# A change to a kernel

A Trainium2 kernel in raw Bass. Each change is traced through the code before it is run; then its result is given, and at the end why.

## The inputs

From the reference program:

~~~python
kernel_name = 'mk_adaln_d1_jaxref_r4_92e646'
~~~

The reference program's inputs, by name, type and shape:

~~~text
L0_attn_x: float32 [4, 2048, 256]
L0_attn_log_tau: float32 [64]
L0_attn_log_dt: float32 []
L0_attn_mix: float32 [256, 64]
L0_attn_D: float32 [256]
L0_attn_norm1_w: float32 [256]
L0_attn_norm1_b: float32 [256]
L0_attn_norm2_w: float32 [256]
L0_attn_norm2_b: float32 [256]
L0_attn_fc1_w: float32 [1024, 256]
L0_attn_fc1_b: float32 [1024]
L0_attn_fc2_w: float32 [256, 1024]
L0_attn_fc2_b: float32 [256]
L0_ffn_weight: float32 [256, 256]
L0_ffn_aux_weight1: float32 [256, 256]
L0_ffn_aux_weight2: float32 [256, 256]
L0_ffn_bias: float32 [256]
L0_c: float32 [4, 256]
L0_wmod: float32 [256, 1536]
~~~

## The kernel

This version passes the check below. Parts that the changes do not touch are left out, as marked.

~~~python
from contextlib import ExitStack
import concourse.bass as bass
from concourse import mybir
F32 = mybir.dt.float32
F32R = mybir.dt.float32r
ALU = mybir.AluOpType
ACT = mybir.ActivationFunctionType
P = 128
BANK = 512
EPS = 1e-5
GATE_MIN = 0.25
LOG1P_TERMS = 9
FC2_LAG = 3
HID_RING = 4
SLOT_CHANS = 16
SLOTS = 2
def adaln_block(nc, x, log_tau, log_dt, mix, D, n1w, n1b, n2w, n2b, fc1_w, fc1_b, fc2_w, fc2_b,
                w0, w1, w2, fbias, cond, wmod, out):
    B, T, C = x.shape
    N = mix.shape[1]
    HID = fc1_w.shape[0]
    G = T // P
    KB = C // P
    MB = HID // P
    HALF = P // 2
    TILES = G * B
    NMOD = wmod.shape[1] // C
    MOD_BANKS = NMOD * C // BANK
    SA, CA, GA, SB, CB, GB, GAB2 = range(NMOD + 1)
    BANK_CHANS = BANK // TILES
    CONV_BANKS = C // BANK_CHANS
    assert N == HALF and B * C == 2 * BANK and KB == 2 and G % 4 == 0 and 2 * HALF == P
    top = slice(0, HALF)
    bot = slice(HALF, P)
    with ExitStack() as ctx:
        def tile(stack, name, shape, dt=F32, side="left"):
            return stack.enter_context(nc.sbuf_tensor(name, shape, dt, side=side))
        def sem(name):
            return ctx.enter_context(nc.semaphore(name))
# ... lines 40 to 45 left out
        ident = tile(ctx, "ident", [P, P])
        n2w_c = tile(ctx, "n2w_c", [P, KB])
        n2b_c = tile(ctx, "n2b_c", [P, KB])
        fc1b_c = tile(ctx, "fc1b_c", [P, MB])
        cb_c = tile(ctx, "cb_c", [P, KB, B])
        sb_c = tile(ctx, "sb_c", [P, KB, B])
        mhalf = tile(ctx, "mhalf", [P, B])
        bn = tile(ctx, "bn", [P, 2, B, 6])
        mv = tile(ctx, "mv", [P, 2, 3, B])
        ve = tile(ctx, "ve", [P, 2, B])
        rstd = tile(ctx, "rstd", [P, 2, 2, B])
        nmr = tile(ctx, "nmr", [P, 2, 2, B])
# ... lines 58 to 77 left out
        decay = tile(setup, "decay", [P, 3, P])
# ... lines 79 to 89 left out
        zh = tile(conv, "zh", [P, G, B, C])
        toep = tile(conv, "toep", [P, SLOTS, SLOT_CHANS, HALF])
        early = ExitStack()
        xa = tile(early, "xa", [P, 2, B, C], side="right")
        a_t = tile(early, "a_t", [P, B, C], side="right")
        sa_t = tile(early, "sa_t", [P, B, C], side="right")
        st = tile(early, "st", [P, 2, B, C], side="right")
        ym = tile(early, "ym", [P, B, C], side="right")
        mixw = tile(early, "mixw", [P, C], side="right")
        w_z = tile(early, "w_z", [P, P], side="right")
        e_y = tile(early, "e_y", [P, P], side="right")
        d_g = tile(early, "d_g", [HALF, P], side="right")
        early.close()
        fc1_hi = tile(ctx, "fc1_hi", [P, KB, HID], F32R, side="right")
        fc1_lo = tile(ctx, "fc1_lo", [P, KB, HID], F32R, side="right")
# ... lines 105 to 110 left out
        xr = tile(ctx, "xr", [P, 2, B, C])
# ... lines 112 to 124 left out
        ps = ctx.enter_context(nc.psum_tensor("ps", [P, 8, BANK], F32))
        acc, f1, tr, fo = (ps[:, 2 * i:2 * i + 2, :] for i in range(4))
        def by_batch(pair):
            return pair.rearrange("p a n -> p (a n)").rearrange("p (b c) -> p b c", c=C)
        mod_d = nc.dram_tensor("mod_d", (B, NMOD + 1, C), F32, kind="Internal").ap()
        toep_d = nc.dram_tensor("toep_d", (HALF, C, HALF), F32, kind="Internal").ap()
        x_g = x.rearrange("b (g p) c -> g p b c", p=P)
# ... lines 132 to 134 left out
        a_in, gates_in, mod_columns_in = sem("a_in"), sem("gates_in"), sem("mod_columns_in")
        x_in = [sem("x_in0"), sem("x_in1")]
# ... lines 137 to 142 left out
        decay_done, mix_tr, mix_step, wz_tr, wz_done, dg_done = (sem("decay_done"), sem("mix_tr"), sem("mix_step"),
                                                                 sem("wz_tr"), sem("wz_done"), sem("dg_done"))
        k_mm, k_step, k_ready = sem("k_mm"), sem("k_step"), sem("k_ready")
        f_step, f_ready, p_mm, p_done = sem("f_step"), sem("f_ready"), sem("p_mm"), sem("p_done")
        ffn_tr, ffn_trd, ffn_mm, m12_done, wf_done, wf_split = (sem("ffn_tr"), sem("ffn_trd"), sem("ffn_mm"), sem("m12_done"),
                                                                sem("wf_done"), sem("wf_split"))
        bn_done = [sem("bn_x"), sem("bn_h")]
        parts_done = [sem("parts_x"), sem("parts_h")]
        mv_done = [sem("mv_x"), sem("mv_h")]
        ve_done = [sem("ve_x"), sem("ve_h")]
        rstd_done = [sem("rstd_x"), sem("rstd_h")]
        nmr_done = [sem("nmr_x"), sem("nmr_h")]
        z_done, za_done, h_done, zh_done = sem("z_done"), sem("za_done"), sem("h_done"), sem("zh_done")
        z_mm, st_done, y_mul, y_mm, y_added = sem("z_mm"), sem("st_done"), sem("y_mul"), sem("y_mm"), sem("y_added")
        conv_mm, conv_added, p_added = sem("conv_mm"), sem("conv_added"), sem("p_added")
        wt_tr, wt_hi, wt_lo = sem("wt_tr"), sem("wt_hi"), sem("wt_lo")
        zn_done, zn_tr, gT_done, g_split = sem("zn_done"), sem("zn_tr"), sem("gT_done"), sem("g_split")
# ... lines 160 to 164 left out
        def live(k):
            return not isinstance(k, int) or 0 <= k < G
        def after(k):
            return not isinstance(k, int) or k >= 0
        def sweep(eng, step, first, last, full_from, full_to):
            for t in range(first, full_from):
                step(t, t % 2)
            with eng.Fori(full_from // 2, (full_to + 1) // 2) as pair:
                for par in range(2):
                    step(pair * 2 + par, par)
            for t in range(full_to + 1, last + 1):
                step(t, t % 2)
        STEPS = dict(first=-1, last=G + 1, full_from=2, full_to=G - 3)
        def group(t, k):
            return t[:, k, :, :] if isinstance(k, int) else t[:, bass.ds(k, 1), :, :].rearrange("p o b c -> p (o b) c")
        def dram_group(t, k):
            return t[k, :, :, :] if isinstance(k, int) else t[bass.ds(k, 1), :, :, :].rearrange("o p b c -> (o p) b c")
        def conv_chans(n):
            return slice(n * BANK_CHANS, (n + 1) * BANK_CHANS)
        def over_batches(t):
            return t.unsqueeze(1).to_broadcast([P, B, C])
        def column(v):
            return v.rearrange("(k p) -> p k", p=P)
        def spread(v, parts):
            return v.unsqueeze(0).to_broadcast([parts, v.shape[0]])
        POOL_TABLES = 14
        N_SP = LOG1P_TERMS + 9
        FC1_BANKS = KB * HID // BANK
        WEIGHT_BANKS = FC1_BANKS + MB * C // BANK
        block = ctx.enter_context(nc.Block())
        def weight_banks(fc1, fc2):
            banks = [fc1[:, k, q * BANK:(q + 1) * BANK] for k in range(KB) for q in range(HID // BANK)]
            return banks + [fc2[:, 2 * q:2 * q + 2, :].rearrange("p m c -> p (m c)") for q in range(MB // 2)]
        @block.sync
        def _(sp):
            def load_x(k, par):
                sp.dma_start(xa[:, par, :, :], dram_group(x_g, k)).then_inc(x_in[par], 16)
            sp.dma_start(wm[:, :, :], wmod.rearrange("(k p) n -> p k n", p=P)).then_inc(wmod_in, 16)
            load_x(0, 0)
            load_x(1, 1)
            sp.dma_start(n1w_t[:, :], spread(n1w, P)).then_inc(norm1_in, 16)
            sp.dma_start(n1b_t[:, :], spread(n1b, P)).then_inc(norm1_in, 16)
            for i, w in enumerate((w0, w1, w2)):
                sp.dma_start(wn[:, i, :, :], w.rearrange("(k p) n -> p k n", p=P)).then_inc(ffn_in, 16)
            sp.dma_start(fb_t[:, :], spread(fbias, P)).then_inc(columns_in, 16)
            sp.wait_ge(mod_rows, 1)
            sp.dma_start(mod_d, modr[:, :, :]).then_inc(mod_out, 16)
            sp.wait_ge(mod_out, 16)
            def rows(q, t, s):
                src = bass.AP(tensor=mod_d.tensor, offset=q * C, ap=[[0, P], [(NMOD + 1) * C, B], [1, C]])
                sp.dma_start(t[:, :, :], src).then_inc(s, 16)
# ... lines 216 to 219 left out
            with nc.allow_non_contiguous_dma(reason="a few hundred words, once"):
                for q, t in ((CB, cb_c), (SB, sb_c)):
                    for k in range(KB):
                        src = bass.AP(tensor=mod_d.tensor, offset=q * C + k * P, ap=[[1, P], [(NMOD + 1) * C, B]])
                        sp.dma_start(t[:, k, :], src).then_inc(mod_columns_in, 16)
            sp.wait_ge(k_ready, 1)
            for k in range(KB):
                row = kpad[:, k, :]
                src = bass.AP(tensor=row.tensor, offset=row.offset + HALF - 1, ap=[row.ap[0], [-1, HALF], [1, HALF]])
                sp.dma_start(toep_d[:, k * P:(k + 1) * P, :].rearrange("s c t -> c s t"), src).then_inc(k_out, 16)
            def step_x(k, par):
                sp.wait_ge(h_done, k - 1)
                load_x(k, par)
            def load_toep(slot):
                ring = slot % SLOTS
                for half in range(2):
                    src = toep_d[:, slot * SLOT_CHANS:(slot + 1) * SLOT_CHANS, :]
                    sp.dma_start(toep[half * HALF:(half + 1) * HALF, ring, :, :], src).then_inc(toep_in[ring], 16)
            for k in range(2, 4):
                step_x(k, k % 2)
            sp.wait_ge(k_out, 16 * KB)
            sp.wait_ge(wf_split, 1)
            sp.wait_ge(p_done, G // B)
            for slot in range(SLOTS):
                load_toep(slot)
            with sp.Fori(2, G // 2) as pair:
                for par in range(2):
                    step_x(pair * 2 + par, par)
            sp.wait_ge(y_added, G)
            for q in range(WEIGHT_BANKS):
                if q >= 2:
                    sp.wait_ge(wt_tr, q - 1)
                if q < FC1_BANKS:
                    k, m = q // (MB // 4), q % (MB // 4) * 4
# ... lines 254 to 263 left out
            def step(i, par):
                if live(i - 2):
                    sp.wait_ge(out_done, i - 1)
                    sp.dma_start(dram_group(out_g, i - 2), tb[:, :, :]).then_inc(stored, 16)
                if live(i):
                    if isinstance(i, int) and i == 0:
                        sp.wait_ge(conv_added, CONV_BANKS)
                    sp.dma_start(xr[:, par, :, :], dram_group(x_g, i)).then_inc(xr_in[par], 16)
# ... lines 272 to 274 left out
        def _(pool):
            steps = [0]
            def alone(ins):
                steps[0] += 1
                ins.then_inc(tables_set, 1)
                pool.wait_ge(tables_set, steps[0])
            def count(t, pattern, base):
                alone(pool.iota(t, pattern=pattern, base=base, channel_multiplier=0, allow_small_or_imprecise_dtypes=True))
            alone(pool.memset(ones[:, :], 1.0))
            pool.affine_select(out=ident[:, :], in_=ones[:, :], compare_op=ALU.is_equal, fill=0.0, base=0,
                               pattern=[[-1, P]], channel_multiplier=1).then_inc(ident_set, 1)
            pool.wait_ge(ident_set, 1)
            alone(pool.memset(mhalf[:, :], -0.5))
            count(times[:, 0, :], [[1, P]], 0)
            count(times[:, 3, 0:G], [[P, G]], 0)
            count(times[top, 1, :], [[-1, P]], P - 1)
# ... lines 291 to 297 left out
            alone(pool.memset(st[top, 0, :, :], 0.0))
            alone(pool.memset(gk[:, :, :], 0.0))
            assert steps[0] == POOL_TABLES
            def rsqrt(which, n, par):
                pool.wait_ge(ve_done[which], n)
                pool.tensor_tensor(rstd[:, which, par, :], ve[:, which, :], mhalf[:, :], ALU.pow) \
                    .then_inc(rstd_done[which], 1)
            def step(t, par):
                k = t + 1
                if live(k):
                    rsqrt(0, k + 1, 1 - par)
                if live(t):
                    rsqrt(1, t + 1, par)
                if live(k):
                    if isinstance(k, int) and k == 0:
                        pool.wait_ge(a_in, 32)
                    pool.wait_ge(z_done, k + 1)
                    pool.tensor_tensor(xa[:, 1 - par, :, :], xa[:, 1 - par, :, :], a_t[:, :, :], ALU.mult).then_inc(za_done, 1)
                    pool.wait_ge(za_done, k + 1)
                    pool.tensor_tensor(group(h, k), xa[:, 1 - par, :, :], sa_t[:, :, :], ALU.add).then_inc(h_done, 1)
            sweep(pool, step, **STEPS)
            pool.wait_ge(p_done, G // B)
            for n in range(CONV_BANKS):
                hc = h[:, :, :, conv_chans(n)]
                pool.wait_ge(conv_added, n + 1)
                pool.tensor_tensor(hc, hc, p_tab[:, :, conv_chans(n)].unsqueeze(2).to_broadcast([P, G, B, BANK_CHANS]),
                                   ALU.add).then_inc(p_added, 1)
            pool.wait_ge(gates_in, 48)
            def main(i, par):
                if live(i - 1):
                    pool.wait_ge(s2_done, i)
                    pool.wait_ge(xg_done, i)
                    pool.tensor_tensor(xr[:, 1 - par, :, :], s1[:, :, :], xr[:, 1 - par, :, :], ALU.add).then_inc(x2_done, 1)
                if live(i - 2):
                    pool.wait_ge(tanh_done, i - 1)
                    pool.tensor_tensor(tb[:, :, :], tb[:, :, :], gb_t[:, :, :], ALU.mult).then_inc(gated, 1)
                if live(i - 1):
                    rsqrt(1, G + i, 1 - par)
                if live(i + 1):
                    rsqrt(0, G + i + 2, 1 - par)
                if live(i):
                    if isinstance(i, int):
                        pool.wait_ge(xr_in[par], (i // 2 + 1) * 16)
                    elif par == 0:
                        pool.wait_ge(xr_in[0], i * 8 + 16)
                    else:
                        pool.wait_ge(xr_in[1], i * 8 + 8)
                    pool.tensor_tensor(xr[:, par, :, :], xr[:, par, :, :], gab2_t[:, :, :], ALU.add).then_inc(xg_done, 1)
            sweep(pool, main, **STEPS)
        @block.scalar
        def _(act):
# ... lines 349 to 377 left out
            act.wait_ge(ffn_mm, 1)
            act.copy(m12[:, :, :].rearrange("p k c -> p (k c)"), acc[:, 0, :]).then_inc(m12_done, 1)
            act.wait_ge(ffn_mm, 2)
            act.copy(wf[:, :, :].rearrange("p k c -> p (k c)"), acc[:, 1, :]).then_inc(wf_done, 1)
            for r in range(G // B):
                act.wait_ge(p_mm, r + 1)
                act.copy(p_tab[:, r * B:(r + 1) * B, :], by_batch((f1, fo)[r % 2])).then_inc(p_done, 1)
            def normed(out_of, in_of, which, par, done):
                for b in range(B):
                    last = act.activation(out_of[:, b, :], in_of[:, b, :], ACT.Identity,
                                          bias=nmr[:, which, par, b:b + 1], scale=rstd[:, which, par, b:b + 1])
                last.then_inc(done, 1)
            def step(t, par):
                if live(t - 1):
                    act.wait_ge(z_mm, t)
                    if after(t - 3):
                        act.wait_ge(y_mul, t - 2)
                    act.copy(st[bot, 1 - par, :, :], by_batch(acc)[bot, :, :])
                    act.copy(st[top, par, :, :], by_batch(acc)[top, :, :]).then_inc(st_done, 1)
                if live(t + 1):
                    act.wait_ge(nmr_done[0], t + 2)
                    normed(xa[:, 1 - par, :, :], xa[:, 1 - par, :, :], 0, 1 - par, z_done)
                if live(t):
                    if isinstance(t, int) and t == 0:
                        act.wait_ge(wz_done, 1)
                        act.wait_ge(dg_done, 1)
                        act.wait_ge(k_out, 16 * KB)
                        act.wait_ge(mod_out, 16)
                        act.wait_ge(wf_split, 1)
                        act.wait_ge(p_done, G // B)
                    act.wait_ge(nmr_done[1], t + 1)
                    normed(group(zh, t), group(h, t), 1, par, zh_done)
            sweep(act, step, **STEPS)
            act.wait_ge(y_added, G)
            for q, dst in enumerate(weight_banks(fc1_hi, fc2_hi)):
                act.wait_ge(wt_tr, q + 1)
                act.copy(dst, tr[:, q % 2, :]).then_inc(wt_hi, 1)
            act.wait_ge(conv_added, CONV_BANKS)
            def main(i, par):
                def gelu(m):
                    act.wait_ge(fc1_mm, i * MB + m + 1)
                    if m >= 2 or after(i - 1):
                        act.wait_ge(hid_split, i * MB + m - 1)
                    act.activation(gel[:, m % 2, :], f1[:, m % 2, :], ACT.Gelu, bias=fc1b_c[:, m:m + 1]).then_inc(gelu_done, 1)
                def channel_modulated(k):
                    for b in range(B):
                        last = act.activation(fT[:, k, b * P:(b + 1) * P], fo[:, k, b * P:(b + 1) * P], ACT.Identity,
                                              bias=sb_c[:, k, b:b + 1], scale=cb_c[:, k, b:b + 1])
                    last.then_inc(fT_done, 1)
# ... lines 427 to 432 left out
                    for m in range(1, 4):
                        gelu(m)
                if live(i - 1):
                    act.wait_ge(nmr_done[1], G + i)
                    normed(zf, xr[:, 1 - par, :, :], 1, 1 - par, zf_done)
                if live(i):
                    gelu(4)
                    gelu(5)
                if live(i + 1):
                    act.wait_ge(nmr_done[0], G + i + 2)
                    normed(zn, group(h, i + 1), 0, 1 - par, zn_done)
                if live(i):
                    gelu(6)
# ... lines 446 to 464 left out
        def _(v):
# ... lines 466 to 472 left out
            def chain(ins):
                done[0] += 1
                ins.then_inc(sp_step, 1)
                v.wait_ge(sp_step, done[0])
# ... lines 477 to 493 left out
            def mod(ins):
                steps[0] += 1
                ins.then_inc(mod_step, 1)
                v.wait_ge(mod_step, steps[0])
# ... lines 498 to 514 left out
            v.tensor_tensor(mixb[top, :], mixps[top, :], n1b_t[top, :], ALU.mult)
            v.tensor_tensor(mixb[HALF:HALF + 1, :], drow[HALF:HALF + 1, :], n1b_t[HALF:HALF + 1, :], ALU.mult).then_inc(mix_step, 1)
            v.wait_ge(wz_tr, 1)
            v.tensor_copy(w_z[:, :], tr[:, 0, 0:P]).then_inc(wz_done, 1)
            v.wait_ge(decay_done, 1)
            v.wait_ge(ident_set, 1)
            v.tensor_scalar(d_g[:, :], ident[top, :], decay[top, 2, 1:2], None, ALU.mult).then_inc(dg_done, 1)
            v.tensor_tensor(dcol[:, 0, :], dcol[:, 0, :], dcol[:, 1, :], ALU.mult).then_inc(k_step, 1)
            v.wait_ge(k_mm, 1)
            v.tensor_copy(kpad[:, :, HALF - 1:P - 1], tr[:, 1, 0:P].rearrange("p (k d) -> p k d", k=KB)).then_inc(k_step, 1)
            v.wait_ge(k_step, 2)
            v.tensor_tensor(kpad[:, :, HALF - 1], kpad[:, :, HALF - 1], dcol[:, 0, :], ALU.add).then_inc(k_ready, 1)
            v.tensor_tensor_scan(f_first[:, :], ones[top, :], decay[top, 0, :], 0.0, ALU.mult, ALU.add).then_inc(f_step, 1)
            v.wait_ge(f_step, 1)
            v.tensor_scalar(gk[:, 0, 0:G], decay[top, 2, 0:G], f_first[:, P - 1:P], None, ALU.mult).then_inc(f_step, 1)
            v.wait_ge(f_step, 2)
            v.tensor_tensor_scan(gk[:, 1, 1:G + 1], ones[top, 0:G], gk[:, 0, 0:G], 0.0, ALU.mult, ALU.add)
            v.tensor_tensor(f_all[top, :, :], f_first[:, :].unsqueeze(1).to_broadcast([HALF, G, P]),
                            decay[top, 2, 0:G].unsqueeze(2).to_broadcast([HALF, G, P]), ALU.mult).then_inc(f_step, 1)
            v.wait_ge(f_step, 3)
            v.tensor_tensor(f_all[top, :, :], f_all[top, :, :],
                            gk[:, 1, 0:G].unsqueeze(2).to_broadcast([HALF, G, P]), ALU.add).then_inc(f_ready, 1)
            v.wait_ge(wf_done, 1)
            v.tensor_copy(wf_hi[:, :, :], wf[:, :, :]).then_inc(f_step, 1)
            v.wait_ge(f_step, 4)
            v.tensor_tensor(wf_lo[:, :, :], wf[:, :, :], wf_hi[:, :, :].bitcast(F32), ALU.subtract).then_inc(wf_split, 1)
            def statistics(src, which, n):
                for b in range(B):
                    last = v.bn_stats(bn[:, which, b, :], src[:, b, :])
                last.then_inc(bn_done[which], 1)
                _, m0, s0, _, m1, s1_ = (bn[:, which, :, i] for i in range(6))
                both, apart, spread_ = (mv[:, which, i, :] for i in range(3))
                v.wait_ge(bn_done[which], n)
                v.tensor_tensor(both, m0, m1, ALU.add)
                v.tensor_tensor(apart, m0, m1, ALU.subtract)
                v.scalar_tensor_tensor(spread_, s0, C * EPS, s1_, ALU.add, ALU.add).then_inc(parts_done[which], 1)
                v.wait_ge(parts_done[which], n)
                v.scalar_tensor_tensor(apart, apart, 0.25, apart, ALU.mult, ALU.mult).then_inc(mv_done[which], 1)
                v.wait_ge(mv_done[which], n)
                v.scalar_tensor_tensor(ve[:, which, :], spread_, 1.0 / C, apart, ALU.mult, ALU.add) \
                    .then_inc(ve_done[which], 1)
            def shift(which, n, par):
                v.wait_ge(rstd_done[which], n)
                v.scalar_tensor_tensor(nmr[:, which, par, :], mv[:, which, 0, :], -0.5, rstd[:, which, par, :],
                                       ALU.mult, ALU.mult).then_inc(nmr_done[which], 1)
            def step(t, par):
                if live(t + 1):
                    if isinstance(t, int):
                        v.wait_ge(x_in[1 - par], 16 * ((t + 1) // 2 + 1))
                    elif par == 0:
                        v.wait_ge(x_in[1], t * 8 + 16)
                    else:
                        v.wait_ge(x_in[0], t * 8 + 24)
                    statistics(xa[:, 1 - par, :, :], 0, t + 2)
                if live(t):
                    v.wait_ge(h_done, t + 1)
                    statistics(group(h, t), 1, t + 1)
                if live(t + 1):
                    shift(0, t + 2, 1 - par)
                if live(t - 1):
                    v.wait_ge(st_done, t)
                    if after(t - 2):
                        v.wait_ge(y_mm, t - 1)
                    v.tensor_tensor(ym[:, :, :], st[:, 1 - par, :, :], over_batches(mixw[:, :]), ALU.mult).then_inc(y_mul, 1)
                if live(t):
                    shift(1, t + 1, par)
                if live(t - 2):
                    v.wait_ge(y_mm, t - 1)
                    v.tensor_tensor(group(h, t - 2), group(h, t - 2), by_batch(f1), ALU.add).then_inc(y_added, 1)
            sweep(v, step, **STEPS)
            def low_part(lo, whole, hi, done):
                v.tensor_tensor(lo, whole, hi.bitcast(F32), ALU.subtract).then_inc(done, 1)
            for q, (lo, hi) in enumerate(zip(weight_banks(fc1_lo, fc2_lo), weight_banks(fc1_hi, fc2_hi))):
                v.wait_ge(wt_hi, q + 1)
                low_part(lo, tr[:, q % 2, :], hi, wt_lo)
            for n in range(CONV_BANKS):
                v.wait_ge(conv_mm, n + 1)
                hc = h[:, :, :, conv_chans(n)].rearrange("p g b c -> p (g b) c")
                bank = ps[:, n % 4, :].rearrange("p (c t) -> p t c", t=TILES)
                v.tensor_tensor(hc, hc, bank, ALU.add).then_inc(conv_added, 1)
            def main(i, par):
                def split_hidden(m):
                    ring = m % HID_RING
                    v.wait_ge(gelu_done, i * MB + m + 1)
                    if m >= HID_RING or after(i - 1):
                        v.wait_ge(fc2_mm, i * MB + m + 1 - HID_RING)
                    v.tensor_copy(hid_hi[:, ring, :], gel[:, m % 2, :]).then_inc(hid_hi_done, 1)
                    v.wait_ge(hid_hi_done, i * MB + m + 1)
                    low_part(hid_lo[:, ring, :], gel[:, m % 2, :], hid_hi[:, ring, :], hid_split)
                if live(i - 1):
# ... lines 605 to 608 left out
                    v.wait_ge(s1_done, i)
                    v.tensor_tensor(s1[:, :, :], s1[:, :, :], ga_t[:, :, :], ALU.mult).then_inc(s2_done, 1)
                if live(i - 2):
                    v.wait_ge(f_mm, i - 1)
                    if after(i - 3):
                        v.wait_ge(stored, 16 * (i - 2))
                    v.tensor_tensor(tb[:, :, :], by_batch(fo), over_batches(fb_t[:, :]), ALU.add).then_inc(fb_done, 1)
                if live(i):
                    split_hidden(0)
                if live(i - 1):
                    v.wait_ge(x2_done, i)
                    statistics(xr[:, 1 - par, :, :], 1, G + i)
                if live(i):
                    split_hidden(1)
                if live(i - 2):
                    v.wait_ge(gated, i - 1)
                    v.tensor_tensor(tb[:, :, :], tb[:, :, :], xr[:, par, :, :], ALU.add).then_inc(out_done, 1)
                if live(i - 1):
                    shift(1, G + i, 1 - par)
                if live(i):
                    split_hidden(2)
                if live(i + 1):
                    statistics(group(h, i + 1), 0, G + i + 2)
                if live(i):
                    split_hidden(3)
                if live(i + 1):
                    shift(0, G + i + 2, 1 - par)
                if live(i):
                    for m in range(4, 8):
                        split_hidden(m)
# ... lines 639 to 654 left out
        def _(pe):
            def mm(o, lhs, rhs, start, stop):
                return pe.matmul(o, lhs, rhs, start=start, stop=stop)
# ... lines 658 to 695 left out
                    last = mm(by_batch((f1, fo)[r % 2])[:, b, :], f_all[0:HALF + 1, r * B + b, :], mixb[0:HALF + 1, :], True, True)
                last.then_inc(p_mm, 1)
            def step(t, par):
                if live(t - 1):
                    pe.wait_ge(y_mul, t)
                    if after(t - 2):
                        pe.wait_ge(y_added, t - 1)
                    else:
                        pe.wait_ge(p_done, G // B)
                    for b in range(B):
                        last = mm(by_batch(f1)[:, b, :], e_y[:, :], ym[:, b, :], True, True)
                    last.then_inc(y_mm, 1)
                if live(t):
                    pe.wait_ge(zh_done, t + 1)
                    first = isinstance(t, int) and t == 0
                    if first:
                        pe.wait_ge(wz_done, 1)
                        pe.wait_ge(wf_done, 1)
                        pe.wait_ge(dg_done, 1)
                    else:
                        pe.wait_ge(st_done, t)
                    for b in range(B):
                        last = mm(by_batch(acc)[:, b, :], w_z[:, :], group(zh, t)[:, b, :], True, first)
                        if not first:
                            last = mm(by_batch(acc)[:, b, :], d_g[:, :], st[top, par, b, :], False, True)
                    last.then_inc(z_mm, 1)
            sweep(pe, step, **STEPS)
            for q in range(WEIGHT_BANKS):
                pe.wait_ge(fc_in[q % 2], 16 * (q // 2 + 1))
                if q >= 2:
# ... lines 726 to 729 left out
                last.then_inc(wt_tr, 1)
            pe.wait_ge(y_added, G)
            for c in range(C):
                ring, place = c // SLOT_CHANS % SLOTS, c % SLOT_CHANS
# ... lines 734 to 744 left out
            def transposes(dst, src, ready, n, done):
                pe.wait_ge(ready, n)
                for k in range(KB):
                    for b in range(B):
                        last = pe.transpose(dst[:, k, b * P:(b + 1) * P], src[:, b, k * P:(k + 1) * P], ident[:, :])
                last.then_inc(done, 1)
            def main(i, par):
                def fc1(m):
                    if m == 0:
                        pe.wait_ge(g_split, i + 1)
                    if m >= 2 or after(i - 1):
                        pe.wait_ge(gelu_done, i * MB + m - 1)
                    terms = [(w, g, k) for k in range(KB) for w, g in ((fc1_hi, g_hi), (fc1_hi, g_lo), (fc1_lo, g_hi))]
                    for n, (w, g, k) in enumerate(terms):
                        last = mm(f1[:, m % 2, :], w[:, k, m * P:(m + 1) * P], g[:, k, :], n == 0, n == len(terms) - 1)
                    last.then_inc(fc1_mm, 1)
                def fc2(m):
                    ring = m % HID_RING
                    pe.wait_ge(hid_split, i * MB + m + 1)
                    if m == 0 and after(i - 1):
                        pe.wait_ge(s1_done, i)
                    for b in range(B):
                        for n, (w, g) in enumerate(((fc2_hi, hid_hi), (fc2_lo, hid_hi), (fc2_hi, hid_lo))):
                            last = pe.matmul(by_batch(acc)[:, b, :], g[:, ring, b * P:(b + 1) * P], w[:, m, :],
                                             start=m == 0 and n == 0 and b % 2 == 0, stop=m == MB - 1 and n == 2,
                                             skip_group_check=True)
                    last.then_inc(fc2_mm, 1)
# ... lines 772 to 801 left out
_INS = ["L0_attn_x", "L0_attn_log_tau", "L0_attn_log_dt", "L0_attn_mix", "L0_attn_D", "L0_attn_norm1_w", "L0_attn_norm1_b",
        "L0_attn_norm2_w", "L0_attn_norm2_b", "L0_attn_fc1_w", "L0_attn_fc1_b", "L0_attn_fc2_w", "L0_attn_fc2_b",
        "L0_ffn_weight", "L0_ffn_aux_weight1", "L0_ffn_aux_weight2", "L0_ffn_bias", "L0_c", "L0_wmod"]
def kernel(**inputs):
# ... lines 806 to 811 left out
    for name in _INS:
# ... lines 813 to 816 left out
        args.append(nc.dram_tensor(f"in_{name}_dram", a.shape, _mybir.dt.from_np(a.dtype), kind="ExternalInput").ap())
    shape = inputs["L0_attn_x"].shape
    args.append(nc.dram_tensor("out_0_dram", shape, _mybir.dt.float32, kind="ExternalOutput").ap())
# ... lines 820 to 823 left out
~~~

## The check

Each version is built for the chip and then run in the instruction-level simulator with its race detector on. The run must end, and the outputs must be finite and agree with the reference within bounds. A version can fail by a data race, a semaphore race, a deadlock, NaN or inf, wrong values, a read of memory that it has not written, or a refusal by the build. The simulator fills memory that was never written with NaN and refuses most reads of bytes that still belong to an earlier tile.

## Change 1, to the kernel above

~~~diff
--- before.py
+++ after.py
@@ -49,9 +49,9 @@
         fc1b_c = tile(ctx, "fc1b_c", [P, MB])
         cb_c = tile(ctx, "cb_c", [P, KB, B])
         sb_c = tile(ctx, "sb_c", [P, KB, B])
-        mhalf = tile(ctx, "mhalf", [P, B])
+        mhalf = tile(ctx, "mhalf", [P, 2, B])
         bn = tile(ctx, "bn", [P, 2, B, 6])
-        mv = tile(ctx, "mv", [P, 2, 3, B])
+        mv = tile(ctx, "mv", [P, 3, 2, B])
         ve = tile(ctx, "ve", [P, 2, B])
         rstd = tile(ctx, "rstd", [P, 2, 2, B])
         nmr = tile(ctx, "nmr", [P, 2, 2, B])
@@ -90,15 +90,14 @@
         zh = tile(conv, "zh", [P, G, B, C])
         toep = tile(conv, "toep", [P, SLOTS, SLOT_CHANS, HALF])
         early = ExitStack()
-        xa = tile(early, "xa", [P, 2, B, C], side="right")
         a_t = tile(early, "a_t", [P, B, C], side="right")
         sa_t = tile(early, "sa_t", [P, B, C], side="right")
         st = tile(early, "st", [P, 2, B, C], side="right")
-        ym = tile(early, "ym", [P, B, C], side="right")
+        ym = tile(early, "ym", [P, 2, B, C], side="right")
         mixw = tile(early, "mixw", [P, C], side="right")
         w_z = tile(early, "w_z", [P, P], side="right")
         e_y = tile(early, "e_y", [P, P], side="right")
-        d_g = tile(early, "d_g", [HALF, P], side="right")
+        d_g = tile(early, "d_g", [HALF, 1], side="right")
         early.close()
         fc1_hi = tile(ctx, "fc1_hi", [P, KB, HID], F32R, side="right")
         fc1_lo = tile(ctx, "fc1_lo", [P, KB, HID], F32R, side="right")
@@ -146,14 +145,16 @@
         f_step, f_ready, p_mm, p_done = sem("f_step"), sem("f_ready"), sem("p_mm"), sem("p_done")
         ffn_tr, ffn_trd, ffn_mm, m12_done, wf_done, wf_split = (sem("ffn_tr"), sem("ffn_trd"), sem("ffn_mm"), sem("m12_done"),
                                                                 sem("wf_done"), sem("wf_split"))
-        bn_done = [sem("bn_x"), sem("bn_h")]
-        parts_done = [sem("parts_x"), sem("parts_h")]
-        mv_done = [sem("mv_x"), sem("mv_h")]
-        ve_done = [sem("ve_x"), sem("ve_h")]
-        rstd_done = [sem("rstd_x"), sem("rstd_h")]
-        nmr_done = [sem("nmr_x"), sem("nmr_h")]
+        bn_both, parts_both, mv_both, ve_both, rstd_both, nmr_both = (
+            sem("bn_both"), sem("parts_both"), sem("mv_both"), sem("ve_both"), sem("rstd_both"), sem("nmr_both"))
+        bn_done = [sem("bn_x1"), sem("bn_x2")]
+        parts_done = [sem("parts_x1"), sem("parts_x2")]
+        mv_done = [sem("mv_x1"), sem("mv_x2")]
+        ve_done = [sem("ve_x1"), sem("ve_x2")]
+        rstd_done = [sem("rstd_x1"), sem("rstd_x2")]
+        nmr_done = [sem("nmr_x1"), sem("nmr_x2")]
         z_done, za_done, h_done, zh_done = sem("z_done"), sem("za_done"), sem("h_done"), sem("zh_done")
-        z_mm, st_done, y_mul, y_mm, y_added = sem("z_mm"), sem("st_done"), sem("y_mul"), sem("y_mm"), sem("y_added")
+        z_mm, st_done, carried, y_mul, y_mm, y_added = sem("z_mm"), sem("st_done"), sem("carried"), sem("y_mul"), sem("y_mm"), sem("y_added")
         conv_mm, conv_added, p_added = sem("conv_mm"), sem("conv_added"), sem("p_added")
         wt_tr, wt_hi, wt_lo = sem("wt_tr"), sem("wt_hi"), sem("wt_lo")
         zn_done, zn_tr, gT_done, g_split = sem("zn_done"), sem("zn_tr"), sem("gT_done"), sem("g_split")
@@ -174,6 +175,9 @@
                     step(pair * 2 + par, par)
             for t in range(full_to + 1, last + 1):
                 step(t, t % 2)
+        def kinds(t):
+            return slice(0 if live(t + 2) else 1, 2 if live(t) else 1)
+        FIRST_STEPS = dict(first=-2, last=G + 1, full_from=2, full_to=G - 3)
         STEPS = dict(first=-1, last=G + 1, full_from=2, full_to=G - 3)
         def group(t, k):
             return t[:, k, :, :] if isinstance(k, int) else t[:, bass.ds(k, 1), :, :].rearrange("p o b c -> p (o b) c")
@@ -198,7 +202,11 @@
         @block.sync
         def _(sp):
             def load_x(k, par):
-                sp.dma_start(xa[:, par, :, :], dram_group(x_g, k)).then_inc(x_in[par], 16)
+                if not isinstance(k, int):
+                    sp.wait_ge(x_in[par], (k - par) * 8)
+                elif k >= 2:
+                    sp.wait_ge(x_in[par], k // 2 * 16)
+                sp.dma_start(group(h, k), dram_group(x_g, k)).then_inc(x_in[par], 16)
             sp.dma_start(wm[:, :, :], wmod.rearrange("(k p) n -> p k n", p=P)).then_inc(wmod_in, 16)
             load_x(0, 0)
             load_x(1, 1)
@@ -227,24 +235,19 @@
                 row = kpad[:, k, :]
                 src = bass.AP(tensor=row.tensor, offset=row.offset + HALF - 1, ap=[row.ap[0], [-1, HALF], [1, HALF]])
                 sp.dma_start(toep_d[:, k * P:(k + 1) * P, :].rearrange("s c t -> c s t"), src).then_inc(k_out, 16)
-            def step_x(k, par):
-                sp.wait_ge(h_done, k - 1)
-                load_x(k, par)
             def load_toep(slot):
                 ring = slot % SLOTS
                 for half in range(2):
                     src = toep_d[:, slot * SLOT_CHANS:(slot + 1) * SLOT_CHANS, :]
                     sp.dma_start(toep[half * HALF:(half + 1) * HALF, ring, :, :], src).then_inc(toep_in[ring], 16)
-            for k in range(2, 4):
-                step_x(k, k % 2)
+            with sp.Fori(1, G // 2) as pair:
+                for par in range(2):
+                    load_x(pair * 2 + par, par)
             sp.wait_ge(k_out, 16 * KB)
             sp.wait_ge(wf_split, 1)
             sp.wait_ge(p_done, G // B)
             for slot in range(SLOTS):
                 load_toep(slot)
-            with sp.Fori(2, G // 2) as pair:
-                for par in range(2):
-                    step_x(pair * 2 + par, par)
             sp.wait_ge(y_added, G)
             for q in range(WEIGHT_BANKS):
                 if q >= 2:
@@ -284,7 +287,7 @@
             pool.affine_select(out=ident[:, :], in_=ones[:, :], compare_op=ALU.is_equal, fill=0.0, base=0,
                                pattern=[[-1, P]], channel_multiplier=1).then_inc(ident_set, 1)
             pool.wait_ge(ident_set, 1)
-            alone(pool.memset(mhalf[:, :], -0.5))
+            alone(pool.memset(mhalf[:, :, :], -0.5))
             count(times[:, 0, :], [[1, P]], 0)
             count(times[:, 3, 0:G], [[P, G]], 0)
             count(times[top, 1, :], [[-1, P]], P - 1)
@@ -298,24 +301,24 @@
             alone(pool.memset(st[top, 0, :, :], 0.0))
             alone(pool.memset(gk[:, :, :], 0.0))
             assert steps[0] == POOL_TABLES
+            def step(t, par):
+                if live(t + 1):
+                    if isinstance(t, int) and t == -1:
+                        pool.wait_ge(a_in, 32)
+                    pool.wait_ge(z_done, t + 2)
+                    pool.tensor_tensor(group(h, t + 1), group(h, t + 1), a_t[:, :, :], ALU.mult).then_inc(za_done, 1)
+                if live(t + 2) or live(t):
+                    pool.wait_ge(ve_both, t + 3)
+                    pool.tensor_tensor(rstd[:, par, kinds(t), :], ve[:, kinds(t), :], mhalf[:, kinds(t), :], ALU.pow) \
+                        .then_inc(rstd_both, 1)
+                if live(t + 1):
+                    pool.wait_ge(za_done, t + 2)
+                    pool.tensor_tensor(group(h, t + 1), group(h, t + 1), sa_t[:, :, :], ALU.add).then_inc(h_done, 1)
+            sweep(pool, step, **FIRST_STEPS)
             def rsqrt(which, n, par):
                 pool.wait_ge(ve_done[which], n)
-                pool.tensor_tensor(rstd[:, which, par, :], ve[:, which, :], mhalf[:, :], ALU.pow) \
+                pool.tensor_tensor(rstd[:, par, which, :], ve[:, which, :], mhalf[:, which, :], ALU.pow) \
                     .then_inc(rstd_done[which], 1)
-            def step(t, par):
-                k = t + 1
-                if live(k):
-                    rsqrt(0, k + 1, 1 - par)
-                if live(t):
-                    rsqrt(1, t + 1, par)
-                if live(k):
-                    if isinstance(k, int) and k == 0:
-                        pool.wait_ge(a_in, 32)
-                    pool.wait_ge(z_done, k + 1)
-                    pool.tensor_tensor(xa[:, 1 - par, :, :], xa[:, 1 - par, :, :], a_t[:, :, :], ALU.mult).then_inc(za_done, 1)
-                    pool.wait_ge(za_done, k + 1)
-                    pool.tensor_tensor(group(h, k), xa[:, 1 - par, :, :], sa_t[:, :, :], ALU.add).then_inc(h_done, 1)
-            sweep(pool, step, **STEPS)
             pool.wait_ge(p_done, G // B)
             for n in range(CONV_BANKS):
                 hc = h[:, :, :, conv_chans(n)]
@@ -332,9 +335,9 @@
                     pool.wait_ge(tanh_done, i - 1)
                     pool.tensor_tensor(tb[:, :, :], tb[:, :, :], gb_t[:, :, :], ALU.mult).then_inc(gated, 1)
                 if live(i - 1):
-                    rsqrt(1, G + i, 1 - par)
+                    rsqrt(1, i, 1 - par)
                 if live(i + 1):
-                    rsqrt(0, G + i + 2, 1 - par)
+                    rsqrt(0, i + 2, 1 - par)
                 if live(i):
                     if isinstance(i, int):
                         pool.wait_ge(xr_in[par], (i // 2 + 1) * 16)
@@ -385,18 +388,17 @@
             def normed(out_of, in_of, which, par, done):
                 for b in range(B):
                     last = act.activation(out_of[:, b, :], in_of[:, b, :], ACT.Identity,
-                                          bias=nmr[:, which, par, b:b + 1], scale=rstd[:, which, par, b:b + 1])
+                                          bias=nmr[:, par, which, b:b + 1], scale=rstd[:, par, which, b:b + 1])
                 last.then_inc(done, 1)
             def step(t, par):
+                if live(t + 1):
+                    act.wait_ge(nmr_both, t + 2)
+                    normed(group(h, t + 1), group(h, t + 1), 0, 1 - par, z_done)
                 if live(t - 1):
                     act.wait_ge(z_mm, t)
                     if after(t - 3):
                         act.wait_ge(y_mul, t - 2)
-                    act.copy(st[bot, 1 - par, :, :], by_batch(acc)[bot, :, :])
-                    act.copy(st[top, par, :, :], by_batch(acc)[top, :, :]).then_inc(st_done, 1)
-                if live(t + 1):
-                    act.wait_ge(nmr_done[0], t + 2)
-                    normed(xa[:, 1 - par, :, :], xa[:, 1 - par, :, :], 0, 1 - par, z_done)
+                    act.copy(st[bot, 1 - par, :, :], by_batch(acc)[bot, :, :]).then_inc(st_done, 1)
                 if live(t):
                     if isinstance(t, int) and t == 0:
                         act.wait_ge(wz_done, 1)
@@ -405,9 +407,9 @@
                         act.wait_ge(mod_out, 16)
                         act.wait_ge(wf_split, 1)
                         act.wait_ge(p_done, G // B)
-                    act.wait_ge(nmr_done[1], t + 1)
+                    act.wait_ge(nmr_both, t + 3)
                     normed(group(zh, t), group(h, t), 1, par, zh_done)
-            sweep(act, step, **STEPS)
+            sweep(act, step, **FIRST_STEPS)
             act.wait_ge(y_added, G)
             for q, dst in enumerate(weight_banks(fc1_hi, fc2_hi)):
                 act.wait_ge(wt_tr, q + 1)
@@ -433,13 +435,13 @@
                     for m in range(1, 4):
                         gelu(m)
                 if live(i - 1):
-                    act.wait_ge(nmr_done[1], G + i)
+                    act.wait_ge(nmr_done[1], i)
                     normed(zf, xr[:, 1 - par, :, :], 1, 1 - par, zf_done)
                 if live(i):
                     gelu(4)
                     gelu(5)
                 if live(i + 1):
-                    act.wait_ge(nmr_done[0], G + i + 2)
+                    act.wait_ge(nmr_done[0], i + 2)
                     normed(zn, group(h, i + 1), 0, 1 - par, zn_done)
                 if live(i):
                     gelu(6)
@@ -518,7 +520,7 @@
             v.tensor_copy(w_z[:, :], tr[:, 0, 0:P]).then_inc(wz_done, 1)
             v.wait_ge(decay_done, 1)
             v.wait_ge(ident_set, 1)
-            v.tensor_scalar(d_g[:, :], ident[top, :], decay[top, 2, 1:2], None, ALU.mult).then_inc(dg_done, 1)
+            v.tensor_copy(d_g[:, :], decay[top, 2, 1:2]).then_inc(dg_done, 1)
             v.tensor_tensor(dcol[:, 0, :], dcol[:, 0, :], dcol[:, 1, :], ALU.mult).then_inc(k_step, 1)
             v.wait_ge(k_mm, 1)
             v.tensor_copy(kpad[:, :, HALF - 1:P - 1], tr[:, 1, 0:P].rearrange("p (k d) -> p k d", k=KB)).then_inc(k_step, 1)
@@ -538,50 +540,63 @@
             v.tensor_copy(wf_hi[:, :, :], wf[:, :, :]).then_inc(f_step, 1)
             v.wait_ge(f_step, 4)
             v.tensor_tensor(wf_lo[:, :, :], wf[:, :, :], wf_hi[:, :, :].bitcast(F32), ALU.subtract).then_inc(wf_split, 1)
-            def statistics(src, which, n):
+            def aggregate(which, bn_sem, parts_sem, mv_sem, ve_sem, n):
+                _, m0, s0, _, m1, s1_ = (bn[:, which, :, i] for i in range(6))
+                both, apart, spread_ = (mv[:, i, which, :] for i in range(3))
+                v.wait_ge(bn_sem, n)
+                v.tensor_tensor(both, m0, m1, ALU.add)
+                v.tensor_tensor(apart, m0, m1, ALU.subtract)
+                v.scalar_tensor_tensor(spread_, s0, C * EPS, s1_, ALU.add, ALU.add).then_inc(parts_sem, 1)
+                v.wait_ge(parts_sem, n)
+                v.scalar_tensor_tensor(apart, apart, 0.25, apart, ALU.mult, ALU.mult).then_inc(mv_sem, 1)
+                v.wait_ge(mv_sem, n)
+                v.scalar_tensor_tensor(ve[:, which, :], spread_, 1.0 / C, apart, ALU.mult, ALU.add).then_inc(ve_sem, 1)
+            def bn_of(src, which):
                 for b in range(B):
                     last = v.bn_stats(bn[:, which, b, :], src[:, b, :])
-                last.then_inc(bn_done[which], 1)
-                _, m0, s0, _, m1, s1_ = (bn[:, which, :, i] for i in range(6))
-                both, apart, spread_ = (mv[:, which, i, :] for i in range(3))
-                v.wait_ge(bn_done[which], n)
-                v.tensor_tensor(both, m0, m1, ALU.add)
-                v.tensor_tensor(apart, m0, m1, ALU.subtract)
-                v.scalar_tensor_tensor(spread_, s0, C * EPS, s1_, ALU.add, ALU.add).then_inc(parts_done[which], 1)
-                v.wait_ge(parts_done[which], n)
-                v.scalar_tensor_tensor(apart, apart, 0.25, apart, ALU.mult, ALU.mult).then_inc(mv_done[which], 1)
-                v.wait_ge(mv_done[which], n)
-                v.scalar_tensor_tensor(ve[:, which, :], spread_, 1.0 / C, apart, ALU.mult, ALU.add) \
-                    .then_inc(ve_done[which], 1)
-            def shift(which, n, par):
-                v.wait_ge(rstd_done[which], n)
-                v.scalar_tensor_tensor(nmr[:, which, par, :], mv[:, which, 0, :], -0.5, rstd[:, which, par, :],
-                                       ALU.mult, ALU.mult).then_inc(nmr_done[which], 1)
+                return last
             def step(t, par):
-                if live(t + 1):
+                if live(t + 2):
                     if isinstance(t, int):
-                        v.wait_ge(x_in[1 - par], 16 * ((t + 1) // 2 + 1))
+                        v.wait_ge(x_in[par], 16 * ((t + 2) // 2 + 1))
                     elif par == 0:
-                        v.wait_ge(x_in[1], t * 8 + 16)
+                        v.wait_ge(x_in[0], t * 8 + 32)
                     else:
-                        v.wait_ge(x_in[0], t * 8 + 24)
-                    statistics(xa[:, 1 - par, :, :], 0, t + 2)
+                        v.wait_ge(x_in[1], t * 8 + 24)
+                    last = bn_of(group(h, t + 2), 0)
                 if live(t):
                     v.wait_ge(h_done, t + 1)
-                    statistics(group(h, t), 1, t + 1)
-                if live(t + 1):
-                    shift(0, t + 2, 1 - par)
+                    last = bn_of(group(h, t), 1)
+                if live(t + 2) or live(t):
+                    last.then_inc(bn_both, 1)
+                    aggregate(kinds(t), bn_both, parts_both, mv_both, ve_both, t + 3)
+                if live(t - 1):
+                    v.wait_ge(z_mm, t)
+                    if after(t - 2):
+                        v.wait_ge(carried, t - 1)
+                    v.scalar_tensor_tensor(st[top, par, :, :], st[top, 1 - par, :, :], d_g[:, 0:1], by_batch(acc)[top, :, :],
+                                           ALU.mult, ALU.add).then_inc(carried, 1)
+                if live(t + 2) or live(t):
+                    v.wait_ge(rstd_both, t + 3)
+                    v.scalar_tensor_tensor(nmr[:, par, kinds(t), :], mv[:, 0, kinds(t), :], -0.5, rstd[:, par, kinds(t), :],
+                                           ALU.mult, ALU.mult).then_inc(nmr_both, 1)
                 if live(t - 1):
                     v.wait_ge(st_done, t)
-                    if after(t - 2):
-                        v.wait_ge(y_mm, t - 1)
-                    v.tensor_tensor(ym[:, :, :], st[:, 1 - par, :, :], over_batches(mixw[:, :]), ALU.mult).then_inc(y_mul, 1)
-                if live(t):
-                    shift(1, t + 1, par)
+                    if after(t - 3):
+                        v.wait_ge(y_mm, t - 2)
+                    v.tensor_tensor(ym[:, 1 - par, :, :], st[:, 1 - par, :, :], over_batches(mixw[:, :]), ALU.mult) \
+                        .then_inc(y_mul, 1)
                 if live(t - 2):
                     v.wait_ge(y_mm, t - 1)
                     v.tensor_tensor(group(h, t - 2), group(h, t - 2), by_batch(f1), ALU.add).then_inc(y_added, 1)
-            sweep(v, step, **STEPS)
+            sweep(v, step, **FIRST_STEPS)
+            def statistics(src, which, n):
+                bn_of(src, which).then_inc(bn_done[which], 1)
+                aggregate(which, bn_done[which], parts_done[which], mv_done[which], ve_done[which], n)
+            def shift(which, n, par):
+                v.wait_ge(rstd_done[which], n)
+                v.scalar_tensor_tensor(nmr[:, par, which, :], mv[:, 0, which, :], -0.5, rstd[:, par, which, :],
+                                       ALU.mult, ALU.mult).then_inc(nmr_done[which], 1)
             def low_part(lo, whole, hi, done):
                 v.tensor_tensor(lo, whole, hi.bitcast(F32), ALU.subtract).then_inc(done, 1)
             for q, (lo, hi) in enumerate(zip(weight_banks(fc1_lo, fc2_lo), weight_banks(fc1_hi, fc2_hi))):
@@ -617,22 +632,22 @@
                     split_hidden(0)
                 if live(i - 1):
                     v.wait_ge(x2_done, i)
-                    statistics(xr[:, 1 - par, :, :], 1, G + i)
+                    statistics(xr[:, 1 - par, :, :], 1, i)
                 if live(i):
                     split_hidden(1)
                 if live(i - 2):
                     v.wait_ge(gated, i - 1)
                     v.tensor_tensor(tb[:, :, :], tb[:, :, :], xr[:, par, :, :], ALU.add).then_inc(out_done, 1)
                 if live(i - 1):
-                    shift(1, G + i, 1 - par)
+                    shift(1, i, 1 - par)
                 if live(i):
                     split_hidden(2)
                 if live(i + 1):
-                    statistics(group(h, i + 1), 0, G + i + 2)
+                    statistics(group(h, i + 1), 0, i + 2)
                 if live(i):
                     split_hidden(3)
                 if live(i + 1):
-                    shift(0, G + i + 2, 1 - par)
+                    shift(0, i + 2, 1 - par)
                 if live(i):
                     for m in range(4, 8):
                         split_hidden(m)
@@ -696,6 +711,17 @@
                     last = mm(by_batch((f1, fo)[r % 2])[:, b, :], f_all[0:HALF + 1, r * B + b, :], mixb[0:HALF + 1, :], True, True)
                 last.then_inc(p_mm, 1)
             def step(t, par):
+                if live(t):
+                    pe.wait_ge(zh_done, t + 1)
+                    if isinstance(t, int) and t == 0:
+                        pe.wait_ge(wz_done, 1)
+                        pe.wait_ge(wf_done, 1)
+                    else:
+                        pe.wait_ge(st_done, t)
+                        pe.wait_ge(carried, t)
+                    for b in range(B):
+                        last = mm(by_batch(acc)[:, b, :], w_z[:, :], group(zh, t)[:, b, :], True, True)
+                    last.then_inc(z_mm, 1)
                 if live(t - 1):
                     pe.wait_ge(y_mul, t)
                     if after(t - 2):
@@ -703,23 +729,9 @@
                     else:
                         pe.wait_ge(p_done, G // B)
                     for b in range(B):
-                        last = mm(by_batch(f1)[:, b, :], e_y[:, :], ym[:, b, :], True, True)
+                        last = mm(by_batch(f1)[:, b, :], e_y[:, :], ym[:, 1 - par, b, :], True, True)
                     last.then_inc(y_mm, 1)
-                if live(t):
-                    pe.wait_ge(zh_done, t + 1)
-                    first = isinstance(t, int) and t == 0
-                    if first:
-                        pe.wait_ge(wz_done, 1)
-                        pe.wait_ge(wf_done, 1)
-                        pe.wait_ge(dg_done, 1)
-                    else:
-                        pe.wait_ge(st_done, t)
-                    for b in range(B):
-                        last = mm(by_batch(acc)[:, b, :], w_z[:, :], group(zh, t)[:, b, :], True, first)
-                        if not first:
-                            last = mm(by_batch(acc)[:, b, :], d_g[:, :], st[top, par, b, :], False, True)
-                    last.then_inc(z_mm, 1)
-            sweep(pe, step, **STEPS)
+            sweep(pe, step, **FIRST_STEPS)
             for q in range(WEIGHT_BANKS):
                 pe.wait_ge(fc_in[q % 2], 16 * (q // 2 + 1))
                 if q >= 2:
~~~

### Trace

**Step 1. Hunks in order.**
- Tiles: `mhalf` becomes [P,2,B]; `mv` becomes [P,3,2,B].
- `early`: `xa` goes, `ym` doubles, `d_g` becomes [HALF,1].
- Semaphores: six `*_both` and `carried` are added; the per-kind ones now serve `main` only.
- `kinds(t)` and `FIRST_STEPS` (first=-2) are added.
- SP: `load_x` writes `group(h,k)` and waits on `x_in[par]`; `step_x` and its `h_done` wait go; one `Fori` loads groups 2..G-1.
- Pool: 3-D memset; the step works in place on `h`; `rstd` is indexed [par, which]; `main` counts lose G.
- ACT: `normed` in place on `h`; the `st[top]` copy goes; waits on `nmr_both`.
- DVE: `d_g` is a copy; `aggregate`, `bn_of`; the carry into `st[top,par]`; `ym` ring.
- PE: the z matmul comes first, the `d_g` matmul and the `dg_done` wait go, a `carried` wait is added.

**Step 2. Loads into `h`.** For k=2 the wait is `x_in[0] >= 16`, for k=3 (3-1)*8 = 16 on `x_in[1]`, for k=G-1 (G-2)*8, which is every earlier odd load. One DMA is in flight per semaphore, and each writes its own group. The declaration of `h` is left out.

DVE at t=-2 needs `x_in[0] >= 16`, at t=2 48 (groups 0, 2, 4), at t=3 `x_in[1] >= 48` (groups 1, 3, 5). The counts fit. A load is issued only after the previous one on that semaphore is complete, so each threshold names one DMA.

**Step 3. `*_both` counts.** They rise once per step for t=-2..G-1, so step t brings them to t+3. Pool's `ve_both >= t+3` and DVE's `rstd_both >= t+3` match. ACT normalises group t+1 with slot `1-par`, written at DVE step t-1, whose count is t+2. `kinds` gives 0:1 at t=-2 and -1, 0:2 in the loop, 1:2 at G-2 and G-1.

**Step 4. A cycle?** DVE step t waits `h_done >= t+1`, raised at Pool step t-1, which needs `z_done >= t+1` from ACT step t-1, which needs `nmr_both >= t+1` from DVE step t-2. Pool step t needs `z_done >= t+2`, depending on DVE t-1. PE z(t) needs `carried >= t` and `st_done >= t`, both from step t after `z_mm >= t`. Every chain points backwards; none closes on itself.

**Step 5. Ring slots.** Pool overwrites `rstd[:,par]` at step t after `z_done >= t+2`, which ACT raises after its readers at steps t-1 (kind 0) and t-2 (kind 1). At t=G-1 that wait is not live and only kind 1 of slot 1 is written. Its reader, ACT step G-3, precedes the `z_done = G` that Pool step G-2 waited for. `ym[1-par]` was last read by y_mm number t-2, and `v.wait_ge(y_mm, t - 2)` covers it. `acc` is rewritten only after `st_done` and `carried`. ACT reads the bottom quadrants and DVE the top. The Trainium skill, "PSUM — Partial Sum Buffer", states that different quadrants of one bank ran clean, so no bank conflict arises there.

**Step 6. The carry's value.** Before, `st[top,par]` at step t was w_z·zh(t-1) plus d_g times the previous state. Now it is `st[top,1-par]*d_g + acc[top]`, the same for the top half. The old `d_g` [HALF,P] was `ident[top,:]` scaled, with columns 64..127 zero, so the bottom half gained nothing. At t=1 the input is `st[top,0]`, zeroed by `pool.memset(st[top, 0, :, :], 0.0)`. That memset precedes Pool's `h_done`, which DVE waited for. The operands are one PSUM tensor, one SBUF tensor and an SBUF scalar, all from partition 0, which is legal. `d_g` is covered by ACT's `dg_done` wait, then `zh_done`, `z_mm`.

**Step 7. `st[top]` on DVE: is each same-engine pair ordered?** The skill's page "VectorE: DVE Perf Modes" warns that the drain does not make a same-engine read-after-write safe.
- Read after write: the `ym` multiply at step t reads `st[top,1-par]`, written by the carry of step t-1. `v.wait_ge(carried, t - 1)` earlier in step t covers it.
- Write after read: the carry at step t writes `st[top,par]`, which the multiply of step t-1 read (y_mul number t-1). In the old code ACT wrote it behind `act.wait_ge(y_mul, t - 2)` and the PE chain. At t=2 DVE has waited `z_mm >= 2`; PE issued z(1) before its `y_mul >= 1` wait, so that chain does not cover it. But DVE step 2 waited `bn_both >= 5` on a bn_stats issued after that multiply, and the skill's PSUM page gives VectorE's queue as strict FIFO. A completion of a later DVE instruction was waited for, so this closes for t up to G-1.

**Step 8. The tail, t=G.** `live(G+2)` and `live(G)` are false, so no statistics run. `live(G-1)` is true, so the carry still writes `st[top,0]`. The last reader is the multiply of step G-1, y_mul number G-1. Waits between them:
- step G-1: `y_mm >= G-2`, implying only `y_mul >= G-2`;
- step G: `z_mm >= G`. PE z(G-1) waited `zh_done >= G`, `st_done >= G-1`, `carried >= G-1`. ACT's waits were `y_mul >= G-3` and `nmr_both >= G+2`, both raised before that multiply;
- `carried >= G-1`, also raised before it.

No semaphore chain links the read of `st[top,0]` to this write. Only DVE program order remains, with one instruction between, the `y_added` add.

**Step 9. Does program order suffice for write after read?** The queue is FIFO and the write starts two instructions later, yet the stated warning concerns read-after-write only; on write-after-read within one engine the Trainium skill does not say. The kernel treats same-engine pairs as needing semaphores (`chain`, `alone`, `carried`). The old code ordered every overwrite of `st` through a chain. This pair is ordered by no wait.

**Step 10. Remaining places.** `bn[:,0]` and `mv` rewrites follow waited DVE semaphores in the loop. At step t+1 `both` is rewritten after `bn_both`, which follows the `nmr` read. `main` counts i and i+2 start from fresh semaphores: `statistics(group(h,0),0,1)` at i=-1 gives 1. Removing `xa` shifts which `early` tiles the `fc1` tiles overlay; those writes remain behind `y_added >= G`, which follows the last carry.

**Step 11. Weighing.** Counts, values and operands hold, and no deadlock shows. The one gap is the carry at t=G overwriting `st[top,0]` with no semaphore after the multiply that read it, present in every run. A same-engine write after read may be accepted as ordered, and the early load into `h` rests on omitted lines, so a pass stays possible. The likelier first failure is a reported data race on `st`.

Verdict before the run: it fails with a data race (chance of passing: 42 in 100).

### Result

The version failed with a data race.

~~~text
RaceCondition: Single-core race (core 0)
WRITE(st) without proper synchronization with prior op READ(st) which is DVE instruction #329, but this WRITE is only synchronized with DVE instructions through #328.
Prior Instruction I-1540 : DVE TensorTensor wait:S[y_mm]>=13 out=[dt.float32@ym_set:[[2048, 128], [1, 1024]]] in=[dt.float32@st_set:[[2048, 128], [1, 1024]], dt.float32@mixw_set:[[256, 128], [0, 4], [1, 256]]] op=AluOpType.mult  update:S[y_mul]++1
Current Instruction I-1545 : DVE TensorScalarPtr wait:S[carried]>=15 out=[dt.float32@st_set:[[2048, 64], [1, 1024]]] in=[dt.float32@st_set+1024:[[2048, 64], [1, 1024]], dt.float32@d_g_set:[[1, 64], [1, 1]], dt.float32@ps_set:[[4096, 64], [1, 1024]]] op0=AluOpType.mult reverse0=False op1=AluOpType.add reverse1=False apply_transpose=False is_tensor_scalar_addr=False is_scalar_tensor_tensor=True is_tensor_tensor_scan=False negate_second_output=False  update:S[carried]++1
~~~

## Trying a fix

Step 8 found it. `wait:S[y_mm]>=13` marks the multiply of step 15, DVE #329; `wait:S[carried]>=15` marks the carry of step 16, so G is 16. Synchronization through #328 misses that reader. The overwrite needs `y_mul >= t - 1` before it.

~~~diff
--- before.py
+++ after.py
@@ -575,4 +575,5 @@
                     if after(t - 2):
                         v.wait_ge(carried, t - 1)
+                        v.wait_ge(y_mul, t - 1)
                     v.scalar_tensor_tensor(st[top, par, :, :], st[top, 1 - par, :, :], d_g[:, 0:1], by_batch(acc)[top, :, :],
                                            ALU.mult, ALU.add).then_inc(carried, 1)
~~~

The multiply of step t-1 raises `y_mul` to t-1, so the new wait places its completion before the carry overwrites `st[top, par]`. That increment lies earlier in the DVE program, so no deadlock arises, and later increments of `y_mul` follow the wait. At t=1 the slot has no earlier reader. The remaining risk is a fault in the weight phase or in `main`, with its new counts and shifted tiles, hidden by this race. Chance of passing: 85 in 100.

The patched version passed the check.

The pass confirms that `v.wait_ge(y_mul, t - 1)` orders the reported pair and that the race hid no second fault that the check finds in the weight phase or in `main`; the patched version was not run on a chip. The patch cures the fault and keeps the whole change. From t=2 to G-1 the new wait repeats order that `bn_both` already gives. At t=G it supplies the order that was missing.

## Why change 1 failed

The rule comes from the message: a DVE write must be synchronized with an earlier DVE read of the same bytes, and program order does not count. In the original kernel ACT wrote `st[top, par]` behind `z_mm >= t`, which PE raised in step t-1 after the y matmul's `pe.wait_ge(y_mul, t)`, there t-1. The change put the z matmul ahead of that wait.

Harm on a chip is not settled (not run). The Trainium skill, "PSUM — Partial Sum Buffer", gives VectorE's queue as strict FIFO, and the `y_added` add lies between the pair, so harm is unlikely.

The trace in hindsight. Step 8 decided it: it named the pair, the slot `st[top,0]` and the trip t=G, and its list of waits holds.

The message settles the doubt of steps 9 and 11: the checker does not accept program order for a write after read on DVE. Step 2 (declaration of `h`) rested on left-out lines. The patched version keeps both the early load into `h` and the overlay without `xa`, and it passed, so the check has no objection to either.

To carry over. When a write to a ring slot moves onto the engine that reads the slot, name the wait that covers the last read on every trip, above all the tail trips where `live(...)` drops a wait that had ordered the pair in passing.
